# A change to a kernel

A Trainium2 kernel in raw Bass. Each change is traced through the code before it is run; then its result is given, and at the end why.

## The inputs

From the reference program:

~~~python
kernel_name = 'mk_prb_d2_jaxref_r8_49ae02'
~~~

The reference program's inputs, by name, type and shape:

~~~text
L0_attn_x: float32 [32, 256, 128]
L0_attn_W_qkv: float32 [128, 384]
L0_attn_b_qkv: float32 [384]
L0_attn_W_out: float32 [128, 128]
L0_attn_b_out: float32 [128]
L0_attn_rel_emb_k: float32 [129, 8]
L0_attn_rel_emb_v: float32 [129, 8]
L0_ffn_Wg: float32 [16, 128]
L0_ffn_We_gate: float32 [16, 64, 128]
L0_ffn_We_up: float32 [16, 64, 128]
L0_ffn_We_down: float32 [16, 128, 64]
L0_ffn_Ws_gate: float32 [256, 128]
L0_ffn_Ws_up: float32 [256, 128]
L0_ffn_Ws_down: float32 [128, 256]
L0_ffn_Wsg: float32 [1, 128]
L1_attn_q_w: float32 [128, 128]
L1_attn_k_w: float32 [128, 128]
L1_attn_v_w: float32 [128, 128]
L1_attn_o_w: float32 [128, 128]
L1_ffn_router_w: float32 [16, 128]
L1_ffn_router_b: float32 [16]
L1_ffn_w1: float32 [16, 128, 512]
L1_ffn_b1: float32 [16, 512]
L1_ffn_w2: float32 [16, 512, 128]
L1_ffn_b2: float32 [16, 128]
~~~

## The kernel

This version passes the check below. Parts that the changes do not touch are left out, as marked.

~~~python
import math
from contextlib import ExitStack
import numpy as np
import concourse.bass as bass
from concourse import mybir
from concourse.alu_op_type import AluOpType as ALU
F32 = mybir.dt.float32
BF16 = mybir.dt.bfloat16
F32R = mybir.dt.float32r
I32 = mybir.dt.int32
U32 = mybir.dt.uint32
ACT = mybir.ActivationFunctionType
AX = mybir.AxisListType
P = 128
S = 256
D = 128
H = 16
C = 8
R = 64
KT = S // P
E = 16
HID = 64
SH = 256
NK = E * HID // P + SH // P
FF = 512
EPS = 1e-5
MAGIC = 0x5F3759DF
NCHUNK = E * HID // P
NG = E + 1
# ... lines 30 to 36 stand in the diff
SLOPES = np.asarray([(2.0 ** (-8.0 / H)) ** (i + 1) for i in range(H)], np.float32)
def program(nc, io, nb, cap):
    T = nb * S
    NT = T // P
    SLOTS = E * cap
    JT = cap // P
    ctx = ExitStack()
    with ctx:
        def sb(name, shape, dt=F32):
            return ctx.enter_context(nc.sbuf_tensor(name, shape, dt))
        def sem(name):
            return ctx.enter_context(nc.semaphore(name))
        packed = nc.dram_tensor("packed", (SLOTS + 2 * T, D), F32).ap()
        expert_out = nc.dram_tensor("expert_out", (SLOTS, D), F32).ap()
        xnT0 = nc.dram_tensor("xnT0", (nb, P, S), F32).ap()
        xnT1 = nc.dram_tensor("xnT1", (nb, P, S), F32).ap()
        NU = 2 * S - 1
        rel_v_ext = nc.dram_tensor("rel_v_ext", (NU, C), F32).ap()
        gate_rows = nc.dram_tensor("gate_rows", (E + 1, 512), F32).ap()
# ... lines 56 to 63 left out
        wview, at = {}, 0
        for name, n in WEIGHTS.items():
            wview[name] = weights[:, at:at + n]
# ... lines 67 to 71 left out
        ident = cview["ident"]
# ... lines 73 to 81 left out
        with ExitStack() as pa:
            def sa(name, shape, dt=F32):
                return pa.enter_context(nc.sbuf_tensor(name, shape, dt))
            def bank_a(name):
                return pa.enter_context(nc.psum_tensor(name, [P, 512], F32))
            def sema(name):
                return pa.enter_context(nc.semaphore(name + "_f"))
# ... lines 89 to 93 left out
            U_ps = [bank_a(f"up{i}") for i in range(2)]
# ... lines 95 to 138 left out
            stored = [sema(f"xnT_stored{i}") for i in range(2)]
# ... lines 140 to 160 left out
            block = pa.enter_context(nc.Block())
            @block.sync
            def _(sp):
                def load_x(p):
                    if p >= 2:
                        sp.wait_ge(x_in[p % 2], 16 * (p // 2))
                    sp.dma_start(residual[:, TP * p:TP * p + TP, :],
                                 io["x"][W * p:W * (p + 1), :].rearrange("(n p) d -> p n d", p=P)).then_inc(x_in[p % 2], 16)
                load_x(0)
                sp.dma_start(consts[:, :], io["consts"]).then_inc(consts_in, 16)
                sp.dma_start(weights[:, :], io["weights"]).then_inc(weights_in, 16)
                load_x(1)
                sp.dma_start(ffn_in[:, :], io["ffn_in"]).then_inc(ffn_loaded, 16)
                sp.dma_start(rows[:, :], io["rows"].partition_broadcast(P)).then_inc(rows_in, 16)
                ek, ev = io["rel_k"], io["rel_v"]
                lo, n = S - 1 - R, 2 * R + 1
                sp.dma_start(rel_v_ext[lo:lo + n, :], ev).then_inc(ext_sem, 16)
                sp.dma_start(rel_v_ext[0:lo, :], ev[0:1, :].to_broadcast((lo, C))).then_inc(ext_sem, 16)
                sp.dma_start(rel_v_ext[lo + n:NU, :], ev[n - 1:n, :].to_broadcast((lo, C))).then_inc(ext_sem, 16)
                sp.dma_start(tri_f[:, :], io["tri"]).then_inc(tri_in, 16)
                for half in range(2):
                    sp.dma_start(rel_k[half * D // 2:(half + 1) * D // 2, :],
                                 bass.AP(tensor=ek.tensor, offset=0, ap=[[0, H // 2], [n, C], [1, n]])).then_inc(rel_k_in, 16)
                def broadcast_gates(p):
# ... lines 185 to 192 left out
                    for half in range(2):
                        sp.dma_start(to[each * half:each * half + each, 0:NCHUNK, :],
                                     bass.AP(tensor=gate_rows.tensor, offset=W * half, ap=[[0, each], [2 * W, NCHUNK], [1, W]])
                                     ).then_inc(gate_in[p % 2], 16)
                    sp.dma_start(to[:, NCHUNK, :], bass.AP(tensor=gate_rows.tensor, offset=W * E, ap=[[0, P], [1, W]])
                                 ).then_inc(gate_in[p % 2], 16)
                nz = 2 * NK * P
                for p in range(NP):
# ... lines 201 to 203 left out
                    sp.dma_start(xnT0[2 * p:2 * p + 2].rearrange("b p s -> p b s"),
                                 xnT[p % 2][:, :].rearrange("p (b s) -> p b s", b=2)).then_inc(stored[p % 2], 16)
                    broadcast_gates(p)
                    if p == 0:
                        sp.wait_ge(ext_sem, 48)
                        sp.dma_start(rel_v[:, :], bass.AP(tensor=rel_v_ext.tensor, offset=0, ap=[[C, P], [1, (S + P) * C]])).then_inc(rel_v_in, 16)
# ... lines 210 to 216 left out
                for i in range(2):
                    sp.wait_ge(stored[i], 16 * (NP // 2))
# ... lines 219 to 221 left out
            def _(pool):
                pool.wait_ge(rows_in, 16)
                for c in range(FIRST, NK * NP):
# ... lines 225 to 232 left out
                    if new is not None:
                        pool.wait_ge(xn_done, new + 1)
                        here = residual[:, TP * new:TP * (new + 1), :]
                        pool.tensor_tensor(here, here, rview["bout"].unsqueeze(1).to_broadcast((P, TP, D)), ALU.add).then_inc(bout_added, 1)
                    new = front_pair(c, 9)
                    if new is not None:
# ... lines 239 to 241 left out
                        pool.tensor_tensor(xnT2[new % 3][:, 1, :].bitcast(F32R), xnT[new % 2][:, :], xnT2[new % 3][:, 0, :],
                                           ALU.subtract).then_inc(parts_done, 1)
# ... lines 244 to 247 left out
            def _(act):
                for c in range(FIRST, NK * NP):
# ... lines 250 to 256 left out
                    if new is not None:
                        act.wait_ge(turned, new + 1)
                        if new >= 2:
                            act.wait_ge(stored[new % 2], 16 * (new // 2))
                            act.wait_ge(parts_done, new - 1)
                        act.copy(xnT[new % 2][:, :], M_ps[:, :]).then_inc(xnT_moved, 1)
# ... lines 263 to 265 left out
                        act.copy(xnT2[new % 3][:, 0, :].bitcast(F32R), xnT[new % 2][:, :]).then_inc(upper_done, 1)
                        if new == 0:
                            act.wait_ge(ffn_loaded, 16)
                            act.copy(ffn2[:, 0, :].bitcast(F32R), ffn_in[:, :]).then_inc(split, 1)
# ... lines 270 to 275 left out
                    if new is not None:
# ... lines 277 to 279 left out
                        act.copy(gatesT[:, :], M_ps[0:NG, :]).then_inc(gatesT_moved, 1)
            @block.vector
            def _(dve):
# ... lines 283 to 331 left out
                def gate_values(p):
# ... lines 333 to 340 left out
                    dve.tensor_tensor(gates[:, :, 0:E], oh[:, :, 0, :], oh[:, :, 1, :], ALU.add).then_inc(gates_done, 1)
                def lower_parts():
                    dve.wait_ge(ffn_loaded, 16)
                    dve.wait_ge(split, 1)
                    dve.tensor_tensor(ffn2[:, 1, :].bitcast(F32R), ffn_in[:, :], ffn2[:, 0, :], ALU.subtract).then_inc(split, 1)
                def tables():
# ... lines 347 to 357 left out
                    dve.tensor_tensor(rel_tab[:, 1, 2 * R + 1:3 * R], far[0].to_broadcast((P, R - 1)),
                                      far[1].to_broadcast((P, R - 1)), ALU.subtract).then_inc(prepared, 1)
                def add_ffn(p):
# ... lines 361 to 363 left out
                    dve.tensor_tensor(here, here, D_ps[p % 2][:, :].rearrange("p (t d) -> p t d", d=D), ALU.add).then_inc(added, 1)
                for s in range(FIRST, NK * NP):
# ... lines 366 to 375 left out
                    if front_pair(s, 10) is not None:
                        dve.tensor_tensor(gap[:, :], m8[:, :, 1], m8[:, :, 0], ALU.subtract).then_inc(gap_done, 1)
# ... lines 378 to 383 left out
                    if p >= 0:
                        dve.wait_ge(u_full, s + 1)
                        dve.tensor_tensor(hid[p % 2][:, k, :], ga[s % 2][:, :], U_ps[s % 2][:, :], ALU.mult).then_inc(hid_raw, 1)
# ... lines 387 to 410 left out
            def _(pe):
# ... lines 412 to 438 left out
                def up(p, k):
# ... lines 440 to 452 left out
                def down(p, k):
# ... lines 454 to 472 left out
        with ExitStack() as pm:
            def sm(name, shape, dt=F32):
                return pm.enter_context(nc.sbuf_tensor(name, shape, dt))
            def bank_m(name, n=1):
                return pm.enter_context(nc.psum_tensor(name, [P, 512 * n], F32))
            def semm(name):
                return pm.enter_context(nc.semaphore(name + "_m"))
# ... lines 480 to 495 left out
            bias = [[sm(f"rel_bias{qt}_{i}", [P, 4, S]) for i in range(3)] for qt in range(2)]
# ... lines 497 to 663 left out
            def _(pool):
                for qt in range(2):
                    for i in range(3):
                        pool.memset(bias[qt][i][:, :, :], 0.0).then_inc(bias_zeroed, 1)
                for i in range(2):
                    pool.memset(v_of[i][:, :, :, :], 0.0).then_inc(zeros_set, 1)
                def rows_of(p):
# ... lines 671 to 673 left out
                    pool.tensor_tensor(scat_f[:, :, :], dumpk[:, :, :], sk[:, :, :], ALU.add).then_inc(rows_known, 1)
# ... lines 675 to 704 left out
            def _(act):
                def move(name, b):
                    if name == "q":
# ... lines 708 to 710 left out
                        act.copy(q_raw[:, :], M_ps[:, 0:S]).then_inc(spare_free, 1)
# ... lines 712 to 719 left out
                    if name == "xn2T":
# ... lines 721 to 723 left out
                        act.copy(xn2T[:, :], M_ps[:, :]).then_inc(spare_free, 1)
# ... lines 725 to 729 left out
                for s in STEPS:
# ... lines 731 to 737 left out
                    if 0 <= u < NUL:
# ... lines 739 to 742 left out
                        act.copy(probsT[:, u % UB // 4, u % 4, 0, :, :].rearrange("p j q -> p (j q)"), PT_ps[:, :]).then_inc(moved0, 1)
# ... lines 744 to 746 left out
                    if 0 <= u < NUL and width(u) == S:
                        act.wait_ge(turned, halves_turned(u) + 2)
                        act.copy(probsT[:, u % UB // 4, u % 4, 1, :, :].rearrange("p j q -> p (j q)"), PT_ps[:, :]).then_inc(moved1, 1)
# ... lines 750 to 757 left out
            def _(dve):
# ... lines 759 to 786 left out
                def top_two(p):
                    n = job_no["router1", p]
                    dve.wait_ge(spare_full, n)
                    dve.tensor_tensor(logit[:, :, :], M_ps[:, 0:TP * E].rearrange("p (t e) -> p t e", e=E),
                                      rview["brouter1"].unsqueeze(1).to_broadcast((P, TP, E)), ALU.add).then_inc(spare_free, 1)
# ... lines 792 to 795 left out
                    dve.tensor_tensor(gap[:, :], m8[:, :, 1], m8[:, :, 0], ALU.subtract).then_inc(gap_done, 1)
# ... lines 797 to 804 left out
                    dve.tensor_tensor(chosen[:, :, :], oh[:, :, 0, :], oh[:, :, 1, :], ALU.add).then_inc(chosen_done, 1)
# ... lines 806 to 810 left out
                def slots(p):
# ... lines 812 to 827 left out
                    dve.tensor_scalar(dump_at[:, :, :], dump_at[:, :, :], float(TP * P), None, ALU.add).then_inc(slots_done, 1)
                def slot_weights(p):
# ... lines 830 to 833 left out
                    link(dve.tensor_tensor(slot_w[:, TP * p:TP * (p + 1), :], gk2[:, :, :],
                                           den[:, :].unsqueeze(2).to_broadcast((P, TP, 2)), ALU.mult))
# ... lines 836 to 838 left out
                for s in STEPS:
                    if 0 <= s < NUL:
# ... lines 841 to 844 left out
                        elif s == NU0:
# ... lines 846 to 848 left out
                        for j in range(4):
                            dve.tensor_tensor_reduce(neg[s % 2][:, j, 0:w], S_ps[:, 512 * j:512 * j + w],
                                                     bias_of(s)[:, j, :] if s < NU0 else alibi[:, 4 * j + s % 4, S - w:S],
                                                     1.0, 3e38, ALU.add, ALU.min, low[s % 3][:, j:j + 1]).then_inc(lowest, 1)
# ... lines 853 to 859 left out
                    if s >= 9 and s % 4 == 1 and s // 4 - 2 < 2 * nb:
# ... lines 861 to 864 left out
                        dve.tensor_tensor(z[:, g % 2, :].rearrange("p (a q) -> p a q", q=4),
                                          RV_ps[:, :].rearrange("p (a q) -> p a q", q=4),
                                          cview["mask_rel"].unsqueeze(1).to_broadcast((P, P, 4)), ALU.mult).then_inc(rel_masked, 1)
                    b, r = divmod(s, UB)
                    if 1 <= b <= NB0:
# ... lines 870 to 872 left out
                        if r == 3:
# ... lines 874 to 877 left out
                            dve.tensor_copy(rinv_c[:, :, :, :].rearrange("p t h c -> p (t h) c"),
                                            rinv[:, :, :].rearrange("p t h -> p (t h)").unsqueeze(2).to_broadcast((P, 2 * H, C))
                                            ).then_inc(inverted, 1)
                    for name, b in jobs_at.get(s - 1, ()):
                        if name == "v":
# ... lines 883 to 887 left out
                            for kt in range(KT):
                                to = v_of[b % 2][:, kt, :, :]
                                heads = bass.AP(tensor=to.tensor, offset=to.offset, ap=[to.ap[0], [D + C, 4], [32, 4], [1, C]])
                                made = M_ps[:, kt * D:(kt + 1) * D].rearrange("p (j i c) -> p i j c", i=4, c=C)
                                if b < nb:
                                    ins = dve.tensor_tensor(heads, made, rview["bv"].rearrange("p (j i c) -> p i j c", i=4, c=C), ALU.add)
# ... lines 894 to 896 left out
                        if name == "turn_b":
# ... lines 898 to 900 left out
                            if b < nb:
                                link(dve.tensor_tensor(ctx_all[:, :], M_ps[:, 0:S], ctx_s[:, :], ALU.add))
# ... lines 903 to 905 left out
                        if name == "out":
# ... lines 907 to 909 left out
                            dve.tensor_tensor(here, here, M_ps[:, 0:S].rearrange("p (a d) -> p a d", a=2), ALU.add).then_inc(spare_free, 1)
# ... lines 911 to 936 left out
            def _(pe):
                def project(name, b):
# ... lines 939 to 941 left out
                    if name == "q":
                        pe.wait_ge(xt_in[b % 2], 16 * (b // 2 + 1))
                        ins = pe.matmul(M_ps[:, 0:S], wview["wqkv"][:, 0:D] if b < nb else wview["q1"], xt[b % 2][:, :], start=True, stop=True)
                    if name == "k":
                        ins = pe.matmul(M_ps[:, 0:S], wview["wqkv"][:, D:2 * D] if b < nb else wview["k1"], xt[b % 2][:, :], start=True, stop=True)
                    if name == "v":
                        for i in range(KT):
                            ins = pe.matmul(M_ps[:, i * D:(i + 1) * D], xt[b % 2][:, i * P:(i + 1) * P],
                                            wview["wqkv"][:, 2 * D:3 * D] if b < nb else wview["v1"],
                                            start=True, stop=True)
                    if name in ("turn_a", "turn_b"):
                        if b < nb:
                            pe.wait_ge(rel_masked, 2 * b + 2)
                        if name == "turn_a" or b >= nb:
                            pe.wait_ge(inverted, b + 1)
                            for qt in range(2):
                                ins = pe.matmul(M_ps[:, S + qt * P:S + (qt + 1) * P], rinv_c[:, qt, :, :].rearrange("p h c -> p (h c)"), ident,
                                                start=True, stop=True)
                        where = z[:, :, :].rearrange("p t (g h q) -> p t g h q", g=8, q=4)
                        for t in () if b >= nb else range(0, 2) if name == "turn_a" else range(2, 4):
                            for i in range(4):
                                for j in range(4):
                                    rows = slice(32 * j, 32 * j + 32)
# ... lines 965 to 968 left out
                    if name == "out":
                        pe.wait_ge(spare_free, job_no["turn_b", b])
                        for i in range(2):
                            ins = pe.matmul(M_ps[:, i * D:(i + 1) * D], ctxT[:, i * P:(i + 1) * P], wview["wout"] if b < nb else wview["o1"], start=True, stop=True)
                    if name == "xn2T":
                        pe.wait_ge(xn2_done, b + 1)
                        for i in range(TP):
                            ins = pe.transpose(M_ps[:, i * P:(i + 1) * P], xn2[b % 2][:, i, :], ident)
                    if name == "router1":
                        pe.wait_ge(spare_free, job_no["xn2T", b])
                        for i in range(TP):
                            ins = pe.matmul(M_ps[:, i * E:(i + 1) * E], xn2T[:, i * P:(i + 1) * P], wview["wrouter1"], start=True, stop=True)
# ... lines 981 to 991 left out
                def score(u):
# ... lines 993 to 998 left out
                    for j in range(4):
                        rows = slice(32 * j, 32 * j + 32)
# ... lines 1001 to 1003 left out
                def relative(u):
# ... lines 1005 to 1007 left out
                    for j in range(4):
                        rows = slice(32 * j, 32 * j + 32)
# ... lines 1010 to 1012 left out
                def turn(u, kt):
                    if kt == 0:
                        pe.wait_ge(exped, 4 * (u + 1))
                        if u >= 1 and width(u - 1) == S:
                            pe.wait_ge(moved1, second_halves(u))
                        elif u >= 1:
                            pe.wait_ge(moved0, u)
                    else:
                        pe.wait_ge(moved0, u + 1)
                    for j in range(4):
                        ins = pe.transpose(PT_ps[:, j * P:(j + 1) * P], probs[u % 3][:, j, kt * P:(kt + 1) * P], ident)
                    ins.then_inc(turned, 1)
                def value(u):
# ... lines 1026 to 1035 left out
                    for kt in range(halves):
                        pt = probsT[:, qt, i, kt, :, :]
                        for j in range(4):
                            rows = slice(32 * j, 32 * j + 32)
# ... lines 1040 to 1058 left out
                for s in STEPS:
                    if 0 <= s - 2 < NUL:
                        turn(s - 2, 0)
# ... lines 1062 to 1065 left out
                    if 0 <= s - 2 < NUL and width(s - 2) == S:
                        turn(s - 2, 1)
                    u, ur = s + 1, s + LEAD
                    if 0 <= ur < NUL + LEAD - 1:
                        if 0 <= u - 1:
                            pe.wait_ge(lowest, 4 * u)
                        if ur >= 1:
                            pe.wait_ge(rel_moved, min(ur, NU0))
                        if 0 <= u:
                            ins = score(u)
                        if ur < NU0:
                            ins = relative(ur)
                        ins.then_inc(scored, 1)
                    for name, b in jobs_at.get(s, ()):
                        project(name, b)
        v_of = [sb(f"v1_heads{i}", [P, KT, 4, D]) for i in range(2)]
        zeros_set = sem("zeros_set")
        with ExitStack() as pc:
            def sc(name, shape, dt=F32):
                return pc.enter_context(nc.sbuf_tensor(name, shape, dt))
            def bank_c(name):
                return pc.enter_context(nc.psum_tensor(name, [P, 512], F32))
            T_ps = [bank_c(f"slotsT{i}") for i in range(2)]
# ... lines 1089 to 1199 stand in the diff
            def sbb(name, shape, dt=F32):
                return pb.enter_context(nc.sbuf_tensor(name, shape, dt))
            def bank_b(name):
                return pb.enter_context(nc.psum_tensor(name, [P, 512], F32))
            def semb(name):
                return pb.enter_context(nc.semaphore(name + "_b"))
            S_ps = [bank_b(f"scores1_{j}") for j in range(4)]
            PT_ps = [bank_b(f"probsT1_{k}") for k in range(KT)]
            O_ps = bank_b("values1")
            M_ps = bank_b("projected1")
            xt = [sbb(f"xt1_{i}", [P, S]) for i in range(2)]
            q_of = [sbb(f"q1_heads{i}", [P, 4, S]) for i in range(2)]
            q_raw = sbb("q1_raw", [P, S])
            kT = [sbb(f"kT1_{i}", [P, S]) for i in range(2)]
            neg = [sbb(f"neg_scores1_{i}", [P, 4, S]) for i in range(3)]
            low = [sbb(f"low1_{i}", [P, 4]) for i in range(3)]
            probs = [sbb(f"probs1_{i}", [P, 4, S]) for i in range(3)]
            probsT = [sbb(f"probsT1_s{i}", [P, KT, 4, P]) for i in range(3)]
# ... lines 1218 to 1270 left out
            job_no = {(name, b): n + 1 for n, (_, name, b) in enumerate(job_list)}
# ... lines 1272 to 1275 left out
            block = pb.enter_context(nc.Block())
            def store(sp, b):
                sp.wait_ge(spare_free, job_no["out", b])
                sp.dma_start(io["out"].rearrange("(b i p) d -> b p i d", i=2, p=P)[LATE + b],
                             total[b % 2][:, :, :]).then_inc(written[b % 2], 16)
            @block.sync
            def _(sp):
                for b in range(NB):
# ... lines 1284 to 1286 left out
                    if b >= 3:
                        store(sp, b - 3)
                    if b - 2 in FINISH:
                        e = FINISH.index(b - 2)
                        sp.wait_ge(done_steps, 3 * (e + 1))
                        sp.dma_start(io["out"].rearrange("(b i p) d -> b p i d", i=2, p=P)[e], done_two[:, :, :]).then_inc(done_written, 16)
                for b in range(NB - 3, NB):
                    store(sp, b)
# ... lines 1295 to 1298 left out
            def _(pool):
                def gather(b):
                    for i in range(2):
                        for k in range(2):
                            pool.indirect_dma_start(out=expert_rows[b % 2][:, i, k, :], out_offset=None, in_=expert_out,
                                                    in_offset=bass.IndirectOffsetOnAxis(ap=slot_ids[:, 2 * (LATE + b) + i, k:k + 1], axis=0)
# ... lines 1305 to 1310 left out
                def finish(e):
                    for i in range(2):
                        for k in range(2):
                            pool.indirect_dma_start(out=done_rows[:, i, k, :], out_offset=None, in_=expert_out,
                                                    in_offset=bass.IndirectOffsetOnAxis(ap=slot_ids[:, 2 * e + i, k:k + 1], axis=0)
                                                    ).then_inc(done_gathered, 16)
                    pool.wait_ge(done_gathered, 64 * (e + 1))
                    pool.tensor_tensor(done_weighted[:, :, :, :], done_rows[:, :, :, :],
                                       slot_w[:, 2 * e:2 * e + 2, :].unsqueeze(3).to_broadcast((P, 2, 2, D)), ALU.mult).then_inc(done_steps, 1)
                    pool.wait_ge(done_steps, 3 * e + 1)
                    pool.tensor_tensor(done_one[:, :, :], done_weighted[:, :, 0, :], residual[:, 2 * e:2 * e + 2, :],
                                       ALU.add).then_inc(done_steps, 1)
# ... lines 1323 to 1325 left out
                    pool.tensor_tensor(done_two[:, :, :], done_one[:, :, :], done_weighted[:, :, 1, :], ALU.add).then_inc(done_steps, 1)
                query_heads(0)
                gather(0)
                for b in range(NB):
# ... lines 1330 to 1336 left out
                    pool.tensor_tensor(weighted[:, :, :, :], expert_rows[b % 2][:, :, :, :],
                                       slot_w[:, 2 * (LATE + b):2 * (LATE + b) + 2, :].unsqueeze(3).to_broadcast((P, 2, 2, D)),
                                       ALU.mult).then_inc(rows_weighted, 1)
                    pool.wait_ge(rows_weighted, b + 1)
                    pool.tensor_tensor(with_one[:, :, :], weighted[:, :, 0, :], residual[:, 2 * (LATE + b):2 * (LATE + b) + 2, :],
                                       ALU.add).then_inc(one_added, 1)
# ... lines 1343 to 1347 left out
                    pool.tensor_tensor(with_two[b % 2][:, :, :], with_one[:, :, :], weighted[:, :, 1, :],
                                       ALU.add).then_inc(both_added, 1)
# ... lines 1350 to 1352 left out
            def _(act):
                def move(name, b):
                    n = job_no[name, b]
                    if name == "qk":
# ... lines 1357 to 1359 left out
                        act.copy(q_raw[:, :], M_ps[:, 0:S])
                        act.copy(kT[b % 2][:, :], M_ps[:, S:2 * S]).then_inc(spare_free, 1)
                    elif name == "v":
# ... lines 1363 to 1367 left out
                        for a in range(KT):
                            to = v_of[b % 2][:, a, :, :]
                            ins = act.copy(bass.AP(tensor=to.tensor, offset=to.offset, ap=[to.ap[0], [D + C, 4], [32, 4], [1, C]]),
                                           M_ps[:, a * D:(a + 1) * D].rearrange("p (j i c) -> p i j c", i=4, c=C))
                        ins.then_inc(spare_free, 1)
                for s in STEPS:
                    if 0 <= s < NU1:
# ... lines 1375 to 1380 left out
                        for j in range(2):
                            act.wait_ge(lowest, 4 * s + j + 1)
                            act.activation(probs[s % 3][:, j, 0:w], neg[s % 3][:, j, 0:w], ACT.Exp,
                                           bias=low[s % 3][:, j:j + 1], scale=-1.0,
                                           accum_out=sums[g % 2][:, j, i:i + 1]).then_inc(exped, 1)
                    u = s - 2
                    if 0 <= u < NU1 and half_of(u) == 1:
# ... lines 1388 to 1390 left out
                        act.copy(probsT[u % 3][:, 1, :, :].rearrange("p g q -> p (g q)"), PT_ps[1][:, :]).then_inc(moved1, 1)
                    if 0 <= s < NU1:
                        for j in range(2, 4):
                            act.wait_ge(lowest, 4 * s + j + 1)
                            act.activation(probs[s % 3][:, j, 0:w], neg[s % 3][:, j, 0:w], ACT.Exp,
                                           bias=low[s % 3][:, j:j + 1], scale=-1.0,
# ... lines 1397 to 1400 left out
            def _(dve):
                for s in STEPS:
# ... lines 1403 to 1411 left out
                    if 0 <= s < NU1:
# ... lines 1413 to 1418 left out
                        for j in range(4):
                            dve.tensor_tensor_reduce(neg[s % 3][:, j, 0:w], S_ps[j][:, 0:w],
                                                     alibi[:, 4 * j + i, S - w:S], 1.0, 3e38, ALU.add, ALU.min,
                                                     low[s % 3][:, j:j + 1]).then_inc(lowest, 1)
                    u = s - 2
                    if 0 <= u < NU1:
# ... lines 1425 to 1428 left out
                        if u % 4 == 3:
# ... lines 1430 to 1435 left out
                            dve.tensor_copy(rinv_c[:, :, :], rinv[:, :].unsqueeze(2).to_broadcast((P, H, C))).then_inc(inverted, 1)
                    for name, b in jobs_at.get(s - 1, ()):
                        if name == "out":
# ... lines 1439 to 1442 left out
                            dve.tensor_tensor(total[b % 2][:, :, :], M_ps[:, 0:S].rearrange("p (a d) -> p a d", a=2),
                                              with_two[b % 2][:, :, :], ALU.add).then_inc(spare_free, 1)
            @block.tensor
            def _(pe):
                def project(name, b):
# ... lines 1448 to 1450 left out
                    if name == "qk":
                        pe.wait_ge(xt_in[b % 2], 16 * (b // 2 + 1))
                        pe.matmul(M_ps[:, 0:S], wview["q1"], xt[b % 2][:, :], start=True, stop=True)
                        ins = pe.matmul(M_ps[:, S:2 * S], wview["k1"], xt[b % 2][:, :], start=True, stop=True)
                    elif name == "v":
                        for i in range(KT):
                            ins = pe.matmul(M_ps[:, i * D:(i + 1) * D], xt[b % 2][:, i * P:(i + 1) * P], wview["v1"],
                                            start=True, stop=True)
                    elif name == "out":
                        pe.wait_ge(normed, 2 * b + 2)
                        for i in range(2):
                            ins = pe.matmul(M_ps[:, i * D:(i + 1) * D], ctxT[b % 2][:, i * P:(i + 1) * P], wview["o1"],
                                            start=True, stop=True)
                    ins.then_inc(spare_full, 1)
                def score(u):
# ... lines 1466 to 1471 left out
                    for j in range(4):
                        rows = slice(32 * j, 32 * j + 32)
# ... lines 1474 to 1476 left out
                def turn(u):
                    pe.wait_ge(exped, 4 * (u + 1))
                    for kt in range(half_of(u) + 1):
                        if kt == 0 and u >= 1:
                            pe.wait_ge(moved0, u)
                        if kt == 1 and wide_before(u):
                            pe.wait_ge(moved1, wide_before(u))
                        for j in range(4):
                            ins = pe.transpose(PT_ps[kt][:, j * P:(j + 1) * P], probs[u % 3][:, j, kt * P:(kt + 1) * P], ident)
                        ins.then_inc(turned, 1)
                def value(u):
# ... lines 1488 to 1496 left out
                    for kt in range(n):
                        for j in range(4):
                            rows = slice(32 * j, 32 * j + 32)
                            ins = pe.matmul(O_ps[rows, 0:P], v_of[b % 2][:, kt, i, rows], probsT[u % 3][:, kt, j, :],
                                            start=(i == 0 and kt == 0), stop=(i == 3 and kt == n - 1), skip_group_check=True)
                    if i == 3:
                        pe.wait_ge(inverted, g + 1)
                        ins = pe.matmul(O_ps[:, P:2 * P], rinv_c[:, :, :].rearrange("p h c -> p (h c)"), ident, start=True, stop=True)
                    ins.then_inc(valued, 1)
                for s in STEPS:
                    if 0 <= s - 2 < NU1:
                        turn(s - 2)
# ... lines 1509 to 1514 left out
def shape_constants(nb, cap):
    T = nb * S
    p = np.arange(P)
    back = p[:, None] + P - np.arange(S)[None, :]
    turn = np.zeros((P, 4, 4, 32))
    for t in range(4):
        for i in range(4):
            for ch in range(C):
                turn[32 * t + np.arange(4) * C + ch, t, i, C * i + ch] = 1
    c = {
        "ident": np.eye(P),
        "iota": np.broadcast_to(np.arange(E), (P, E)),
        "dump": (E * cap + p[:, None, None] + P * np.arange(4)[None, :, None] + T * np.arange(2)[None, None, :]).reshape(P, 8),
# ... lines 1528 to 1530 left out
        "pick_head": turn.reshape(P, -1),
# ... lines 1532 to 1535 left out
    return {n: v.astype(np.float32) for n, v in named.items()}
def capacity(tokens):
    return max(1, int(math.ceil(1.25 * tokens * 2 / E)))
def kernel(**inputs):
    import concourse.bacc as bacc
    from concourse.bass_utils import run_bass_kernel_spmd
    a = {k: np.asarray(v) for k, v in inputs.items()}
    nb = a["L0_attn_x"].shape[0]
    T = nb * S
    cap = capacity(T)
    wqkv, bqkv = a["L0_attn_W_qkv"], a["L0_attn_b_qkv"]
    w = {
        "wqkv": wqkv,
        "wout": a["L0_attn_W_out"],
        "wdown": np.concatenate([a["L0_ffn_We_down"].transpose(0, 2, 1).reshape(E * HID, D), a["L0_ffn_Ws_down"].T],
                                axis=0).reshape(NK, P, D).transpose(1, 0, 2).reshape(P, NK * D),
        "wrouter0": np.concatenate([a["L0_ffn_Wg"], a["L0_ffn_Wsg"]], axis=0).T,
        "bq": bqkv[0:D].reshape(P, 1),
        "bk": bqkv[D:2 * D].reshape(P, 1),
# ... lines 1555 to 1560 stand in the diff
        "weights": np.concatenate([w[n] for n in WEIGHTS], axis=1),
        "ffn_in": np.concatenate([a["L0_ffn_We_gate"].reshape(E * HID, D), a["L0_ffn_Ws_gate"],
                                  a["L0_ffn_We_up"].reshape(E * HID, D), a["L0_ffn_Ws_up"]], axis=0).T,
# ... lines 1564 to 1570 stand in the diff
    nc = bacc.Bacc("TRN2", target_bir_lowering=False, num_devices=1)
    io = {k[3:]: nc.dram_tensor(k, v.shape, mybir.dt.from_np(v.dtype), kind="ExternalInput").ap() for k, v in arrays.items()}
    io["out"] = nc.dram_tensor("out_0", (T, D), F32, kind="ExternalOutput").ap()
    program(nc, io, nb, cap)
    r = run_bass_kernel_spmd(nc, [arrays], core_ids=[0])
    return r.results[0]["out_0"].reshape(nb, S, D)
~~~

## The check

Each version is built for the chip and then run in the instruction-level simulator with its race detector on. The run must end, and the outputs must be finite and agree with the reference within bounds. A version can fail by a data race, a semaphore race, a deadlock, NaN or inf, wrong values, a read of memory that it has not written, or a refusal by the build. The simulator fills memory that was never written with NaN and refuses most reads of bytes that still belong to an earlier tile.

## Change 1, to the kernel above

~~~diff
--- before.py
+++ after.py
@@ -30,7 +30,7 @@
 CONSTS = {"ident": P, "iota": E, "dump": 8, "distance": S, "head_scale": 4, "mask_rel": 4, "pick_head": 4 * 4 * 32}
 NCONST = sum(CONSTS.values())
 WEIGHTS = {"wqkv": 3 * D, "wout": D, "wdown": NK * D, "wrouter0": NG, "bq": 1, "bk": 1,
-           "q1": D, "k1": D, "v1": D, "o1": D, "wrouter1": E, "b1": E * FF // P}
+           "q1": D, "k1": D, "v1": D, "o1": D, "wrouter1": E, "b1": E * FF // P, "b2T": E}
 NWEIGHT = sum(WEIGHTS.values())
 ROWS = {"bv": D, "bout": D, "brouter1": E}
 NROW = sum(ROWS.values())
@@ -1089,111 +1089,206 @@
             U_ps = [bank_c(f"up_{i}") for i in range(4)]
             Y_ps = [bank_c(f"down{i}") for i in range(2)]
             FT = FF // P
-            b2 = sc("b2", [P, E, D])
+            W4 = 4 * P
             b1e = [sc(f"b1e{i}", [P, FT]) for i in range(2)]
-            b1_moved = pc.enter_context(nc.semaphore("b1_moved"))
+            b2e = [sc(f"b2e{i}", [P, 1]) for i in range(2)]
             xe = [sc(f"xe{i}", [P, JT, D]) for i in range(2)]
             w1 = [sc(f"w1_{i}", [P, FF]) for i in range(2)]
             w2 = [sc(f"w2_{i}", [P, FT, D]) for i in range(2)]
-            xeT = sc("xeT", [P, cap])
-            he = sc("he", [P, FT, cap])
+            w1p = [sc(f"w1_parts{i}", [P, 2, FF]) for i in range(2)]
+            w2p = [sc(f"w2_parts{i}", [P, 2, FF]) for i in range(2)]
+            xeTp = sc("xeT_parts", [P, 2, cap])
+            he = sc("he", [P, FT, W4])
+            hep = sc("he_parts", [P, 2, FT, cap])
+            yT = [sc(f"yT{i}", [P, W4]) for i in range(2)]
             ye = [sc(f"ye{i}", [P, JT, D]) for i in range(2)]
             csem = {n: pc.enter_context(nc.semaphore(n + "_c")) for n in
-                    ("b2_in", "in0", "in1", "out0", "out1", "tr", "tr_moved", "up", "gelu", "down", "y_moved")}
-            b2_in, in0, in1, out0, out1, tr, tr_moved, up, gelu, down, y_moved = csem.values()
+                    ("biases_moved", "in0", "in1", "out0", "out1", "tr", "tr_moved", "up", "gelu", "down", "y_moved",
+                     "w_upper", "w_lower", "x_upper", "h_upper", "h_lower")}
+            (biases_moved, in0, in1, out0, out1, tr, tr_moved, up, gelu, down, y_moved,
+             w_upper, w_lower, x_upper, h_upper, h_lower) = csem.values()
             loaded, stored = [in0, in1], [out0, out1]
             QT = [(j, min(4, JT - j)) for j in range(0, JT, 4)]
             NQ = len(QT)
+            PASSES = ((0, 0), (0, 1), (1, 0))
             with nc.Block() as block:
                 def experts(engine, body):
                     body(0, 0, True)
                     body(1, 1, True)
-                    with engine.Fori(1, E // 2) as pair:
+                    body(2, 0, False)
+                    body(3, 1, False)
+                    with engine.Fori(2, E // 2) as pair:
                         e = engine.snap(pair * 2)
                         body(e, 0, False)
                         body(e + 1, 1, False)
+                def cols(q):
+                    j0, n = QT[q]
+                    return slice(j0 * P, (j0 + n) * P)
+                def wide(q):
+                    return QT[q][1] * P
                 packed_t = packed[0:SLOTS, :].rearrange("(e p j) d -> e p j d", p=P, j=JT)
                 out_t = expert_out.rearrange("(e p j) d -> e p j d", p=P, j=JT)
                 @block.sync
                 def _(sp):
                     def body(e, i, first):
                         if not first:
-                            sp.wait_ge(down, (e - 1) * NQ)
+                            sp.wait_ge(up, (e - 2) * NQ * FT + 1)
                         sp.dma_start(xe[i][:, :, :], packed_t[bass.ds(e, 1)].rearrange("a p j d -> p (a j) d")).then_inc(loaded[i], 16)
                         sp.dma_start(w1[i][:, :], io["w1"][bass.ds(e, 1)].rearrange("a p f -> p (a f)")).then_inc(loaded[i], 16)
                         sp.dma_start(w2[i][:, :, :], io["w2"][bass.ds(e, 1)].rearrange("a (m p) d -> p (a m) d", p=P)).then_inc(loaded[i], 16)
-                        if first and i == 0:
-                            sp.dma_start(b2[:, :, :].rearrange("p e d -> p (e d)"), io["b2"].partition_broadcast(P)).then_inc(b2_in, 16)
                     experts(sp, body)
+                def all_loaded(engine, e, i, first):
+                    engine.wait_ge(loaded[i], 48 if first else e * 24 + (48 if i == 0 else 24))
                 @block.tensor
                 def _(pe):
+                    def turn(e, i, first, q):
+                        zero = first and i == 0
+                        if zero and q == 2:
+                            pe.wait_ge(tr_moved, 1)
+                        elif not zero:
+                            pe.wait_ge(tr_moved, e * 6 + q - 4)
+                        for j in range(QT[q][1]):
+                            ins = pe.transpose(T_ps[q % 2 if zero else (q + 1) % 2][:, j * P:(j + 1) * P], xe[i][:, QT[q][0] + j, :], ident)
+                        ins.then_inc(tr, 1)
+                    def down_product(e, i, one, q):
+                        pe.wait_ge(h_lower, (e - 1) * NQ * FT + (q + 1) * FT)
+                        if not (one and q < 2):
+                            pe.wait_ge(y_moved, (e - 1) * NQ + q - 1)
+                        for f in range(FT):
+                            for k, (wx, hx) in enumerate(PASSES):
+                                ins = pe.matmul(Y_ps[(1 - i + q) % 2][:, 0:wide(q)], w2p[1 - i][:, wx, f * D:(f + 1) * D].bitcast(F32R),
+                                                hep[:, hx, f, cols(q)].bitcast(F32R), start=(f == 0 and k == 0), stop=(f == FT - 1 and k == 2))
+                        ins.then_inc(down, 1)
+                    def turn_back(e, i, q):
+                        pe.wait_ge(y_moved, (e - 1) * NQ + q + 1)
+                        pe.wait_ge(tr_moved, e * 6 + q - 1)
+                        for j in range(QT[q][1]):
+                            ins = pe.transpose(T_ps[q % 2][:, j * D:(j + 1) * D], yT[(1 - i + q) % 2][:, j * P:(j + 1) * P], ident)
+                        ins.then_inc(tr, 1)
+                    def up_product(e, i, first, q):
+                        zero = first and i == 0
+                        pe.wait_ge(tr_moved, q + 1 if zero else e * 6 + q - 2)
+                        if q == 0:
+                            pe.wait_ge(w_lower, e + 1)
+                        for f in range(FT):
+                            if not (zero and q == 0):
+                                pe.wait_ge(gelu, (e * NQ + q) * FT + f - FT + 1)
+                            for k, (wx, xx) in enumerate(PASSES):
+                                ins = pe.matmul(U_ps[f][:, 0:wide(q)], w1p[i][:, wx, f * P:(f + 1) * P].bitcast(F32R),
+                                                xeTp[:, xx, cols(q)].bitcast(F32R), start=(k == 0), stop=(k == 2))
+                            ins.then_inc(up, 1)
                     def body(e, i, first):
-                        pe.wait_ge(loaded[i], 48 if first else e * 24 + (48 if i == 0 else 24))
-                        for q, (j0, n) in enumerate(QT):
-                            if not (first and i == 0 and q < 2):
-                                pe.wait_ge(tr_moved, e * NQ + q - 1)
-                            for j in range(n):
-                                ins = pe.transpose(T_ps[(i * NQ + q) % 2][:, j * P:(j + 1) * P], xe[i][:, j0 + j, :], ident)
-                            ins.then_inc(tr, 1)
-                        for q, (j0, n) in enumerate(QT):
-                            pe.wait_ge(tr_moved, e * NQ + q + 1)
-                            for f in range(FT):
-                                if not (first and i == 0 and q == 0):
-                                    pe.wait_ge(gelu, (e * NQ + q) * FT + f - FT + 1)
-                                pe.matmul(U_ps[f][:, 0:n * P], w1[i][:, f * P:(f + 1) * P], xeT[:, j0 * P:(j0 + n) * P],
-                                          start=True, stop=True).then_inc(up, 1)
-                        for q, (j0, n) in enumerate(QT):
-                            pe.wait_ge(gelu, (e * NQ + q + 1) * FT)
-                            if not (first and i == 0 and q < 2):
-                                pe.wait_ge(y_moved, e * NQ + q - 1)
-                            for j in range(n):
-                                for f in range(FT):
-                                    ins = pe.matmul(Y_ps[(i * NQ + q) % 2][:, j * D:(j + 1) * D],
-                                                    he[:, f, (j0 + j) * P:(j0 + j + 1) * P], w2[i][:, f, :],
-                                                    start=(f == 0), stop=(f == FT - 1))
-                            ins.then_inc(down, 1)
+                        zero, one = first and i == 0, first and i == 1
+                        all_loaded(pe, e, i, first)
+                        for q in range(NQ):
+                            turn(e, i, first, q)
+                        if not zero:
+                            down_product(e, i, one, 0)
+                            down_product(e, i, one, 1)
+                            turn_back(e, i, 0)
+                            down_product(e, i, one, 2)
+                            turn_back(e, i, 1)
+                        up_product(e, i, first, 0)
+                        if not zero:
+                            turn_back(e, i, 2)
+                        up_product(e, i, first, 1)
+                        up_product(e, i, first, 2)
                     experts(pe, body)
+                    down_product(E, 0, False, 0)
+                    down_product(E, 0, False, 1)
+                    turn_back(E, 0, 0)
+                    down_product(E, 0, False, 2)
+                    turn_back(E, 0, 1)
+                    turn_back(E, 0, 2)
+                b1v = wview["b1"].rearrange("p (e f) -> p e f", f=FT)
+                b2v = wview["b2T"]
                 @block.scalar
                 def _(act):
+                    def move_down(e, i, one, q):
+                        act.wait_ge(down, (e - 1) * NQ + q + 1)
+                        if q == 2:
+                            act.wait_ge(tr, e * 6 + 1)
+                        elif not one:
+                            act.wait_ge(tr, e * 6 + q - 4)
+                        act.activation(yT[(1 - i + q) % 2][:, 0:wide(q)], Y_ps[(1 - i + q) % 2][:, 0:wide(q)], ACT.Identity,
+                                       bias=b2e[1 - i][:, 0:1]).then_inc(y_moved, 1)
                     def body(e, i, first):
-                        for q, (j0, n) in enumerate(QT):
+                        zero, one = first and i == 0, first and i == 1
+                        act.copy(b1e[i][:, :], b1v[:, bass.ds(e, 1), :].rearrange("p a f -> p (a f)"))
+                        act.copy(b2e[i][:, :], b2v[:, bass.ds(e, 1)]).then_inc(biases_moved, 1)
+                        act.wait_ge(biases_moved, e + 1)
+                        all_loaded(act, e, i, first)
+                        if not first:
+                            act.wait_ge(down, (e - 1) * NQ)
+                        act.copy(w1p[i][:, 0, :].bitcast(F32R), w1[i][:, :])
+                        act.copy(w2p[i][:, 0, :].bitcast(F32R), w2[i][:, :, :].rearrange("p f d -> p (f d)")).then_inc(w_upper, 1)
+                        for q in range(NQ):
+                            act.wait_ge(tr, q + 1 if zero else e * 6 + q - 2)
+                            if q == 0 and not zero:
+                                act.wait_ge(up, e * NQ * FT)
+                            act.copy(xeTp[:, 0, cols(q)].bitcast(F32R), T_ps[q % 2 if zero else (q + 1) % 2][:, 0:wide(q)]).then_inc(x_upper, 1)
+                        if not zero:
+                            for q in range(NQ):
+                                move_down(e, i, one, q)
+                        for q in range(NQ):
                             for f in range(FT):
                                 act.wait_ge(up, (e * NQ + q) * FT + f + 1)
-                                if q == 0 and f == 0 and not (first and i == 0):
-                                    act.wait_ge(down, e * NQ)
-                                act.activation(he[:, f, j0 * P:(j0 + n) * P], U_ps[f][:, 0:n * P], ACT.Gelu,
+                                if not (zero and q == 0):
+                                    act.wait_ge(h_lower, (e * NQ + q) * FT + f - FT + 1)
+                                act.activation(he[:, f, 0:wide(q)], U_ps[f][:, 0:wide(q)], ACT.Gelu,
                                                bias=b1e[i][:, f:f + 1]).then_inc(gelu, 1)
-                    b1v = wview["b1"].rearrange("p (e f) -> p e f", f=FT)
-                    def with_bias(e, i, first):
-                        act.copy(b1e[i][:, :], b1v[:, bass.ds(e, 1), :].rearrange("p a f -> p (a f)")).then_inc(b1_moved, 1)
-                        act.wait_ge(b1_moved, e + 1)
-                        body(e, i, first)
-                    experts(act, with_bias)
+                    experts(act, body)
+                    for q in range(NQ):
+                        move_down(E, 0, False, q)
                 @block.vector
                 def _(dve):
+                    def move_back(e, i, early, q):
+                        dve.wait_ge(tr, e * 6 + q + 1)
+                        if q == 0 and not early:
+                            dve.wait_ge(stored[1 - i], e * 8 + 8 * i - 16)
+                        j0, n = QT[q]
+                        dve.tensor_copy(ye[1 - i][:, j0:j0 + n, :], T_ps[q % 2][:, 0:n * D].rearrange("p (j d) -> p j d", d=D)).then_inc(tr_moved, 1)
                     def body(e, i, first):
-                        for q, (j0, n) in enumerate(QT):
-                            dve.wait_ge(tr, e * NQ + q + 1)
-                            if q == 0 and not (first and i == 0):
-                                dve.wait_ge(up, e * NQ * FT)
-                            dve.tensor_copy(xeT[:, j0 * P:(j0 + n) * P], T_ps[(i * NQ + q) % 2][:, 0:n * P]).then_inc(tr_moved, 1)
-                        for q, (j0, n) in enumerate(QT):
-                            dve.wait_ge(down, e * NQ + q + 1)
-                            if first and i == 0 and q == 0:
-                                dve.wait_ge(b2_in, 16)
-                            if q == 0 and not first:
-                                dve.wait_ge(stored[i], e * 8 if i == 0 else (e - 1) * 8)
-                            dve.tensor_tensor(ye[i][:, j0:j0 + n, :], Y_ps[(i * NQ + q) % 2][:, 0:n * D].rearrange("p (j d) -> p j d", d=D),
-                                              b2[:, bass.ds(e, 1), :].to_broadcast((P, n, D)), ALU.add).then_inc(y_moved, 1)
+                        zero = first and i == 0
+                        early = isinstance(e, int) and e < 3
+                        for q in range(NQ):
+                            dve.wait_ge(x_upper, e * NQ + q + 1)
+                            dve.tensor_tensor(xeTp[:, 1, cols(q)].bitcast(F32R), T_ps[q % 2 if zero else (q + 1) % 2][:, 0:wide(q)],
+                                              xeTp[:, 0, cols(q)], ALU.subtract).then_inc(tr_moved, 1)
+                        if not zero:
+                            for q in range(NQ):
+                                move_back(e, i, early, q)
+                        for q in range(NQ):
+                            for f in range(FT):
+                                dve.wait_ge(h_upper, (e * NQ + q) * FT + f + 1)
+                                dve.tensor_tensor(hep[:, 1, f, cols(q)].bitcast(F32R), he[:, f, 0:wide(q)], hep[:, 0, f, cols(q)],
+                                                  ALU.subtract).then_inc(h_lower, 1)
                     experts(dve, body)
+                    for q in range(NQ):
+                        move_back(E, 0, False, q)
                 @block.gpsimd
                 def _(pool):
+                    def store(e, i):
+                        pool.wait_ge(tr_moved, e * 6 + 3)
+                        pool.dma_start(out_t[bass.ds(e - 1, 1)].rearrange("a p j d -> p (a j) d"), ye[1 - i][:, :, :]).then_inc(stored[1 - i], 16)
                     def body(e, i, first):
-                        pool.wait_ge(y_moved, (e + 1) * NQ)
-                        pool.dma_start(out_t[bass.ds(e, 1)].rearrange("a p j d -> p (a j) d"), ye[i][:, :, :]).then_inc(stored[i], 16)
+                        zero = first and i == 0
+                        pool.wait_ge(w_upper, e + 1)
+                        pool.tensor_tensor(w1p[i][:, 1, :].bitcast(F32R), w1[i][:, :], w1p[i][:, 0, :], ALU.subtract)
+                        pool.tensor_tensor(w2p[i][:, 1, :].bitcast(F32R), w2[i][:, :, :].rearrange("p f d -> p (f d)"), w2p[i][:, 0, :],
+                                           ALU.subtract).then_inc(w_lower, 1)
+                        for q in range(NQ):
+                            for f in range(FT):
+                                pool.wait_ge(gelu, (e * NQ + q) * FT + f + 1)
+                                if f == 0 and not zero:
+                                    pool.wait_ge(down, (e - 1) * NQ + q + 1)
+                                pool.tensor_tensor(hep[:, 0, f, cols(q)].bitcast(F32R), he[:, f, 0:wide(q)], he[:, f, 0:wide(q)], ALU.max).then_inc(h_upper, 1)
+                            if q == 0 and not zero:
+                                store(e, i)
                     for i in range(2):
                         pool.memset(v_of[i][:, :, :, :], 0.0).then_inc(zeros_set, 1)
                     experts(pool, body)
+                    store(E, 0)
                     for i in range(2):
                         pool.wait_ge(stored[i], 16 * (E // 2))
         with ExitStack() as pb:
@@ -1555,6 +1650,7 @@
         "q1": a["L1_attn_q_w"], "k1": a["L1_attn_k_w"], "v1": a["L1_attn_v_w"], "o1": a["L1_attn_o_w"],
         "wrouter1": a["L1_ffn_router_w"].T,
         "b1": a["L1_ffn_b1"].reshape(E, FF // P, P).transpose(2, 0, 1).reshape(P, -1),
+        "b2T": a["L1_ffn_b2"].T,
     }
     arrays = {
         "x": a["L0_attn_x"].reshape(T, D),
@@ -1564,7 +1660,7 @@
         "rows": np.concatenate([bqkv[2 * D:3 * D], a["L0_attn_b_out"], a["L1_ffn_router_b"]]),
         "rel_k": a["L0_attn_rel_emb_k"].T,
         "rel_v": a["L0_attn_rel_emb_v"],
-        "w1": a["L1_ffn_w1"], "w2": a["L1_ffn_w2"], "b2": a["L1_ffn_b2"].reshape(-1),
+        "w1": a["L1_ffn_w1"], "w2": a["L1_ffn_w2"],
         **shape_constants(nb, cap),
     }
     arrays = {"in_" + k: np.ascontiguousarray(v) for k, v in arrays.items()}
~~~

### Trace

1. Hunks in order.
- WEIGHTS gains "b2T", E=16 columns.
- Expert phase buffers: `b2` goes. `b2e`, `w1p`, `w2p`, `xeTp`, `hep` and `yT` arrive, and `he` shrinks to four column tiles. The PSUM banks stay T_ps 2, U_ps 4, Y_ps 2.
- Semaphores: `biases_moved`, `w_upper`, `w_lower`, `x_upper`, `h_upper` and `h_lower` are new. `b2_in` and `b1_moved` go.
- `experts` peels four bodies, then `Fori(2, E // 2)`.
- SP reloads on `up`. PE runs the down product one expert late, with three F32R passes and a transpose back.
- ACT splits weights and x, adds b2 and does gelu. DVE makes lower parts and moves results back. Pool makes lower weight parts and upper h parts, and stores.
- Epilogues with E are added on PE, ACT, DVE and Pool.
- The host drops "b2" and adds "b2T".

2. Shapes. The hard-coded 6 requires NQ=3. cap is 40·nb; nb=32 gives 1280, JT=10 and QT (0,4),(4,4),(8,2), so NQ=3; `q == 2` and `turn_back(..., 2)` presuppose NQ=3 too. FT=4.

3. Space. With cap 1280 the growth is w1p 8, w2p 8, xeTp +5, he −12, hep +40, yT +4 and b2 −8 KiB, about +45 KiB. The phase itself takes about 106 KiB. The printed persistent tensors (residual 32, weights about 10, consts about 4, v_of 8 KiB, plus alibi) do not press 208 KiB, though the whole total cannot be formed. PSUM is 8 banks of 8.

4. Operands. Is each F32R operand written as F32R? `w1p`, `w2p`, `xeTp` and `hep` are written in both parts through `.bitcast(F32R)`. Pool's new arithmetic touches only SBUF (`he`, `hep`, `w1`, `w2`, `w1p`, `w2p`), which respects the Trainium skill's PSUM page rule that GpSimd cannot reach PSUM. DVE's lower part of x takes one PSUM input and one SBUF input. The widest matmul output is 512 fp32, one bank. b2T is [D,E], so column e is a per-partition bias for the transposed output.

5. Loads. Expert 2 waits `up` ≥ 1 and expert 4 waits 25. That increment is the first up of e-2, issued behind `pe.wait_ge(w_lower, e + 1)` for e-2 and behind its turns. So xe, w1 and w2 of the slot have been read by PE, ACT (through w_upper) and Pool. `all_loaded` gives 48, 48, 96, 96 for experts 0 to 3 and 408, 408 for 14 and 15, matching eight loads of 48 per slot by the end less none (384).

6. Correction to step 5: 14·24+48=384 and 15·24+24=384, exactly eight loads of 48. The count holds.

7. Weight parts. ACT overwrites `w1p[i]` and `w2p[i]` after `act.wait_ge(down, (e - 1) * NQ)`. At e=2 that is 3, reached when body 1 has finished expert 0's down product. Slot 1 at e=1 is fresh. Pool follows through w_upper.

8. `tr` by hand. Body 0 increments three times, to 3. Each later body increments six times: turns, then turn_backs. Body e starts at 6e−3. Turn q of body 1 ends at 4, 5, 6, and ACT's `e * 6 + q - 2` is the same. Turn_back q ends at 7, 8, 9, and DVE's `e * 6 + q + 1` is the same. `tr_moved` has the same numbers, since DVE increments once per turn and once per turn_back. At e=7, start 39: turns 40..42, backs 43..45, still matching. After body 15 both semaphores stand at 3+15·6=93.

9. T_ps reuse inside a body. Turns use banks 1,0,1 and backs use 0,1,0. Turn 0 of body e waits 6e−4, which is back 1 of e−1, the last user of bank 1. Back 0 waits 6e−1, which is turn 1 of e in bank 0. In body 1 the banks left by expert 0 are 0,1,0, and the waits 2 and 3 cover them. Closed by `pe.wait_ge(tr_moved, e * 6 + q - 4)` and `e * 6 + q - 1`.

10. Y_ps and yT. Banks alternate across experts. `y_moved, (e - 1) * NQ + q - 1` guards the use two earlier. yT reuse waits `tr` 6e+q−4, which is back q+1 of e−1, and for q=2 it waits 6e+1, back 0 of e. Both are the right reader.

11. he and hep. Gelu waits `h_lower` for four positions earlier; DVE's lower part follows Pool's upper part, so both readers are done. Pool's f=0 write of a column block waits for down q+1 of the previous expert, and the blocks are the same `cols(q)`. DVE inherits this through h_upper.

12. Can the steady loop lock? Body e on PE: turns 0 and 1 need old tr_moved values, turn 2 needs DVE's lower part of turn 0, down needs h_lower of e−1, back 0 needs move_down 0, and ACT reaches that after x_upper. Up 0 needs w_lower, which Pool gives at the start of its body. Back 2 then needs y_moved, and tr_moved 6e+1, from DVE's move of back 0. Pool's `store(e, i)` waits 6e+3, reached by DVE before its h_lower work. Nothing there waits on itself.

13. ye reuse: `e * 8 + 8 * i - 16` gives 16 at e=3 (one store of slot 0) and 16 at e=4 (one store of slot 1). At E it gives 112, seven stores. The counts agree.

14. Now the epilogue: do the formulas hold at E=16, where no turns of an expert 16 run? PE goes from body 15 straight to `down_product(E, 0, False, 0)`. That needs h_lower 15·12+4=184, available, and y_moved 44, available. Down product 1 also passes. ACT's `move_down(E, 0, False, 0)` waits `tr` 92 and q=1 waits 93, both available, so y_moved reaches 47.

15. Next `turn_back(E, 0, 0)` runs `pe.wait_ge(tr_moved, e * 6 + q - 1)`, that is 16·6+0−1 = 95. tr_moved stands at 93 from step 8. The only incrementer is DVE, which has finished body 15 and sits in `move_back(E, 0, False, 0)` at `dve.wait_ge(tr, e * 6 + q + 1)`, that is 97. tr stands at 93 and PE is held. Even without PE's wait, three backs would bring tr only to 96.

16. Others depend on the same missing three. `store(E, 0)` waits tr_moved 99, while the possible maximum is 96. ACT's q=2 waits tr 97. Could an omitted turn supply them? `experts(pe, body)` covers 0,1,2,3 and pairs 2..7, sixteen bodies, with no turn after. Nothing else printed adds to `tr` or `tr_moved`.

17. Weighing. The main loop's reuses close by count; the riskiest was the T_ps bank swap between experts. The epilogue reuses formulas that assume three turns of expert 16 which never happen, so PE, DVE, ACT and Pool stop for ever on every schedule. No race or refusal was found ahead of it. The forecast is a deadlock at the end of the expert phase.

Verdict before the run: it deadlocks (chance of passing: 3 in 100).

### Result

The version was refused by the build.

~~~text
AssertionError: tensor_tensor on nc.gpsimd: max with in0 dt.float32, in1 dt.float32 and out dt.float32r has no Pool-engine datapath: with a floating-point out the Pool engine runs only pow, or add, subtract and mult on floating-point inputs (neuron-cc: NCC_IBIR766 "the Pool engine only supports pow/add/subtract/mult for float TensorTensor", or NCC_IXCG966 / NCC_IXCG083 when in0 is a 32- or 64-bit integer); use nc.vector.tensor_tensor
  line 1269, in program: @block.gpsimd
  line 1290, in _: experts(pool, body)
  line 1116, in experts: body(0, 0, True)
  line 1285, in body: pool.tensor_tensor(hep[:, 0, f, cols(q)].bitcast(F32R), he[:, f, 0:wide(q)], he[:, f, 0:wide(q)], ALU.max).then_inc(h_upper, 1)
~~~

## Trying a fix

The build refuses Pool's `ALU.max` at line 1285: both inputs are `he` in float32, the output `hep` is float32r, and for a floating-point output Pool's `tensor_tensor` has only pow, add, subtract and mult. The change introduced this maximum of `he` with itself as a rounding copy. A repair must write the rounded value by a permitted operation. Adding zero does so; Pool already clears `v_of[0]` in this block, and a wait for both `zeros_set` increments orders the reads. Other printed Pool operations use permitted arithmetic. Steps 14 to 16 also found an epilogue deadlock: `tr` and `tr_moved` end body 15 at 93, so DVE needs 94 to 96, ACT 94 and the store 96. `turn_back` needs 93 first, because back 2 of body 15 also used bank 0.

~~~diff
--- before.py
+++ after.py
@@ -1127,4 +1127,6 @@
                 def wide(q):
                     return QT[q][1] * P
+                def last(e):
+                    return isinstance(e, int) and e == E
                 packed_t = packed[0:SLOTS, :].rearrange("(e p j) d -> e p j d", p=P, j=JT)
                 out_t = expert_out.rearrange("(e p j) d -> e p j d", p=P, j=JT)
@@ -1162,5 +1164,5 @@
                     def turn_back(e, i, q):
                         pe.wait_ge(y_moved, (e - 1) * NQ + q + 1)
-                        pe.wait_ge(tr_moved, e * 6 + q - 1)
+                        pe.wait_ge(tr_moved, e * 6 + q - (3 if last(e) else 1))
                         for j in range(QT[q][1]):
                             ins = pe.transpose(T_ps[q % 2][:, j * D:(j + 1) * D], yT[(1 - i + q) % 2][:, j * P:(j + 1) * P], ident)
@@ -1208,5 +1210,5 @@
                         act.wait_ge(down, (e - 1) * NQ + q + 1)
                         if q == 2:
-                            act.wait_ge(tr, e * 6 + 1)
+                            act.wait_ge(tr, e * 6 + (-2 if last(e) else 1))
                         elif not one:
                             act.wait_ge(tr, e * 6 + q - 4)
@@ -1244,5 +1246,5 @@
                 def _(dve):
                     def move_back(e, i, early, q):
-                        dve.wait_ge(tr, e * 6 + q + 1)
+                        dve.wait_ge(tr, e * 6 + q + (-2 if last(e) else 1))
                         if q == 0 and not early:
                             dve.wait_ge(stored[1 - i], e * 8 + 8 * i - 16)
@@ -1270,5 +1272,5 @@
                 def _(pool):
                     def store(e, i):
-                        pool.wait_ge(tr_moved, e * 6 + 3)
+                        pool.wait_ge(tr_moved, e * 6 + (0 if last(e) else 3))
                         pool.dma_start(out_t[bass.ds(e - 1, 1)].rearrange("a p j d -> p (a j) d"), ye[1 - i][:, :, :]).then_inc(stored[1 - i], 16)
                     def body(e, i, first):
@@ -1283,9 +1285,11 @@
                                 if f == 0 and not zero:
                                     pool.wait_ge(down, (e - 1) * NQ + q + 1)
-                                pool.tensor_tensor(hep[:, 0, f, cols(q)].bitcast(F32R), he[:, f, 0:wide(q)], he[:, f, 0:wide(q)], ALU.max).then_inc(h_upper, 1)
+                                pool.tensor_tensor(hep[:, 0, f, cols(q)].bitcast(F32R), he[:, f, 0:wide(q)], zeros[:, 0:wide(q)], ALU.add).then_inc(h_upper, 1)
                             if q == 0 and not zero:
                                 store(e, i)
                     for i in range(2):
                         pool.memset(v_of[i][:, :, :, :], 0.0).then_inc(zeros_set, 1)
+                    pool.wait_ge(zeros_set, 2)
+                    zeros = v_of[0][:, 0, :, :].rearrange("p g d -> p (g d)")
                     experts(pool, body)
                     store(E, 0)
~~~

Addition has a Pool datapath, and the 512 zero columns cover the widest tile without new space. The epilogue waits become 93, 94, 95 on PE, 94 on ACT, 94 to 96 on DVE and 96 for the store; each is reached by the previous transpose back or move. The remaining risks are left-out users of `zeros_set`, register pressure from the loop's many wait expressions, and a race that the refusal hid. A pass is more likely than not. Chance of passing: 70 in 100.

The patched version passed the check.

The pass confirms that the build accepts the addition and that the epilogue ends under the check; the patched version was not run on a chip. The patch cures the refusal and keeps the copy on Pool, giving up no part of the change. The epilogue's new waits were not tested alone, so no run shows the deadlock. PE's last waits of 94 and 95 order slightly more than bank reuse needs: 93 and 94 suffice.

## Why change 1 failed

The rule comes from the build's own message: an operation must have a datapath on the engine, for its input and output dtypes, before any order of events matters. Pool's two weight subtracts, traced just before, are accepted by it. Before the change, Pool did no arithmetic in this phase: it cleared `v_of` and stored results. The maximum of a value with itself served only as a rounding copy, so adding zero replaces it.

On a chip. The build refuses this version, so no program exists and nothing reaches a chip.

The trace in hindsight. Step 4 stopped short. It checked that Pool's operands were in SBUF and that F32R operands were written as F32R, but never tested the operation against the engine. The printed line already showed the operation, the engine and the float32r output, and `sc`, with its default `dt=F32`, gives `he` its float32. Step 17, which found no refusal ahead of the deadlock, missed this one, so its forecast of a deadlock did not come true.

Steps 14 to 16 found a separate fault by count, which the refusal hid; the failing version never reached a run. The recount holds: `tr` and `tr_moved` reach 3 + 15·6 = 93, while `turn_back(E, 0, 0)` waits 95, DVE waits 97 and `store(E, 0)` waits 99.

Step 5's 408 was false and step 6 corrected it to 384.

To carry over. When a change puts elementwise work on Pool, check the ALU operation together with its input and output dtypes, beyond the memory the operands lie in: by this message a `tensor_tensor` there with a floating-point output may be only pow, or add, subtract or mult on floating-point inputs.
